# A change to a kernel

A Trainium2 kernel in Tile for eight cores. Each change is traced through the code before it is run; then its result is given, and at the end why.

## The inputs

From the reference program:

~~~python
kernel_name = 'mk_macaron_d1_jaxref_r8_4e8ae1'
~~~

The reference program's inputs, by name, type and shape, before any split over the cores:

~~~text
L0_attn_x: bfloat16 [4, 512, 128]
L0_attn_in_proj_w: bfloat16 [512, 128]
L0_attn_conv_w: bfloat16 [256, 1, 4]
L0_attn_conv_b: bfloat16 [256]
L0_attn_x_proj_w: bfloat16 [40, 256]
L0_attn_dt_proj_w: bfloat16 [256, 8]
L0_attn_dt_proj_b: bfloat16 [256]
L0_attn_A_log: bfloat16 [256, 16]
L0_attn_D: bfloat16 [256]
L0_attn_out_proj_w: bfloat16 [128, 256]
L0_ffn_gate_w: bfloat16 [8, 128]
L0_ffn_w1: bfloat16 [8, 512, 128]
L0_ffn_w2: bfloat16 [8, 128, 512]
L0_ffn_w3: bfloat16 [8, 512, 128]
~~~

## The kernel

This version passes the check below.

~~~python
from itertools import zip_longest
from concourse import mybir
import concourse.bass as bass
F32 = mybir.dt.float32
BF = mybir.dt.bfloat16
I32 = mybir.dt.int32
U32 = mybir.dt.uint32
AF = mybir.ActivationFunctionType
OP = mybir.AluOpType
AX = mybir.AxisListType
ET = mybir.EngineType
ALL8 = [list(range(8))]
def input_shard_spec():
    return {
        "L0_attn_x": (("core_a", "core_b"), "hbm", None),
        "L0_attn_A_log": ("hbm", None),
        "L0_attn_dt_proj_w": ("hbm", None),
        "L0_attn_dt_proj_b": ("hbm",),
        "L0_attn_D": ("hbm",),
    }
def weave(*gens):
    for _ in zip_longest(*gens):
        pass
def run(gen):
    for _ in gen:
        pass
def kernel(tc, ins, outs):
    nc = tc.nc
    ins = {k: v[(slice(None),) * len(v.shape)] for k, v in ins.items()}
    with tc.sbuf_pool(name="w", bufs=1) as wp, tc.sbuf_pool(name="a", bufs=1) as ap, \
            tc.sbuf_pool(name="d", bufs=3) as dp, tc.psum_pool(name="ps", bufs=1) as ps:
        with tc.manual_schedule(engines={ET.PE, ET.Activation, ET.DVE, ET.SP}):
            body(tc, nc, ins, outs, wp, ap, dp, ps)
def body(tc, nc, ins, outs, wp, ap, dp, ps):
    V, S, G, T = nc.vector, nc.scalar, nc.gpsimd, nc.tensor
    def pbank(tag="h", bufs=4, dt=F32, shape=(128, 512)):
        return ps.tile(list(shape), dt, name="ps_" + tag, tag=tag, bufs=bufs)
    def mbank(dt=F32, shape=(128, 512)):
        return pbank(tag="m", bufs=1, dt=dt, shape=shape)
    def ybank(shape=(128, 512)):
        return pbank(tag="y", bufs=1, shape=shape)
    def abank(shape=(128, 512)):
        return pbank(tag="acc", bufs=2, shape=shape)
    pool_ops = []
    x_bf = ap.tile([128, 2, 128], BF, name="x_bf")
    gw = wp.tile([8, 128], BF, name="gw")
    w1T = wp.tile([128, 1, 4096], BF, name="w1T")
    w3T = wp.tile([128, 1, 4096], BF, name="w3T")
    w2T = wp.tile([128, 4, 1024], BF, name="w2T")
    w1f = ins["L0_ffn_w1"].rearrange("e f h -> (e f) h")
    w3f = ins["L0_ffn_w3"].rearrange("e f h -> (e f) h")
    w2f = ins["L0_ffn_w2"].rearrange("e h f -> (e h) f")
    alog = wp.tile([128, 16], BF, name="alog")
    ipn = wp.tile([128, 4, 128], BF, name="ipn")
    opn = wp.tile([128, 256], BF, name="opn")
    xpn = wp.tile([32, 256], BF, name="xpn")
    xp8 = wp.tile([8, 256], BF, name="xp8")
    dtw = wp.tile([128, 8], BF, name="dtw")
    cw = wp.tile([128, 2, 4], BF, name="cw")
    vec = wp.tile([128, 4], BF, name="vec")
    def ld1(dst, src, a, b):
        nc.sync.dma_start_transpose(out=dst[:, :, a * 512:b * 512], in_=src[a * 512:b * 512])
    def ld2(a, b):
        nc.sync.dma_start_transpose(out=w2T[:, :, a * 128:b * 128], in_=w2f[a * 128:b * 128])
    nc.sync.dma_start(out=x_bf[:], in_=ins["L0_attn_x"].rearrange("b (j p) c -> p (b j) c", p=128))
    nc.scalar.dma_start(out=gw[:], in_=ins["L0_ffn_gate_w"])
    nc.scalar.dma_start(out=alog[:], in_=ins["L0_attn_A_log"])
    ld1(w1T, w1f, 0, 2)
    ld1(w3T, w3f, 0, 2)
    nc.sync.dma_start(out=ipn[:], in_=ins["L0_attn_in_proj_w"].rearrange("(c p) h -> p c h", p=128))
    nc.sync.dma_start(out=cw[:], in_=ins["L0_attn_conv_w"].rearrange("(c p) o k -> p c (o k)", p=128))
    ld2(0, 2)
    ld1(w1T, w1f, 2, 5)
    ld1(w3T, w3f, 2, 5)
    nc.sync.dma_start(out=dtw[:], in_=ins["L0_attn_dt_proj_w"])
    nc.sync.dma_start(out=xpn[:], in_=ins["L0_attn_x_proj_w"][8:40])
    nc.sync.dma_start(out=xp8[:], in_=ins["L0_attn_x_proj_w"][0:8])
    ld1(w1T, w1f, 5, 8)
    ld2(2, 5)
    nc.sync.dma_start(out=opn[:], in_=ins["L0_attn_out_proj_w"])
    nc.sync.dma_start(out=vec[:, 0:2], in_=ins["L0_attn_conv_b"].rearrange("(c p) -> p c", p=128))
    ld1(w3T, w3f, 5, 8)
    nc.sync.dma_start(out=vec[:, 2:3], in_=ins["L0_attn_dt_proj_b"].rearrange("(p o) -> p o", o=1))
    nc.sync.dma_start(out=vec[:, 3:4], in_=ins["L0_attn_D"].rearrange("(p o) -> p o", o=1))
    ld2(5, 8)
    S.preload_act_table_set("natural_log_exp_and_others")
    eps_t = wp.tile([128, 1], F32, name="eps_t")
    V.memset(eps_t[:], 1e-5)
    ones = wp.tile([128, 1], BF, name="ones")
    V.memset(ones[:], 1.0)
    onesf = wp.tile([128, 1], F32, name="onesf")
    V.memset(onesf[:], 1.0)
    xin = ap.tile([128, 515], BF, name="xin")
    V.memset(xin[:, 0:3], 0.0)
    pid_v = V.partition_id()
    b2 = V.snap((pid_v // 2) * 2)
    half = V.snap(pid_v % 2)
    oth = V.snap(1 - half)
    vhs = (half, oth)
    idb = wp.tile([128, 128], BF, name="idb")
    idf = wp.tile([128, 128], F32, name="idf")
    G.affine_select(out=idf[:], in_=onesf[:].broadcast_to([128, 128]), compare_op=OP.is_equal, fill=0.0, base=0,
                    pattern=[[-1, 128]], channel_multiplier=1)
    V.tensor_copy(idb[:], idf[:])
    iota8 = wp.tile([128, 8], F32, name="iota8")
    G.iota(iota8[:], pattern=[[1, 8]], base=0, channel_multiplier=0, allow_small_or_imprecise_dtypes=True)
    def g_stats(xt, js, mv):
        st = dp.tile([128, 2, 6], F32, name="st", tag="st")
        for j in js:
            V.bn_stats(st[:, j, :], xt[:, j, :])
        yield
        for j in js:
            V.bn_aggr(mv[:, j, :], st[:, j, :])
        yield
    def g_rstd_dve(mv, r, js):
        jl = slice(js[0], js[-1] + 1)
        n = len(js)
        v = dp.tile([128, n, 1], F32, name="v", tag="v")
        V.tensor_scalar(v[:], mv[:, jl, 1:2], 1e-5, None, OP.add)
        yield
        yb = dp.tile([128, n, 1], I32, name="yb", tag="yb")
        V.tensor_scalar(yb[:], v[:].bitcast(I32), 1, None, OP.logical_shift_right)
        yield
        yi = dp.tile([128, n, 1], I32, name="yi", tag="yi")
        V.tensor_scalar(yi[:], yb[:], -1.0, 1597463007.0, OP.mult, OP.add)
        yield
        y = yi[:].bitcast(F32)
        for it in range(2):
            t1 = dp.tile([128, n, 1], F32, name="t1", tag="t1")
            V.scalar_tensor_tensor(t1[:], y, -0.5, y, OP.mult, OP.mult)
            yield
            t2 = dp.tile([128, n, 1], F32, name="t2", tag="t2")
            V.tensor_tensor(t2[:], t1[:], v[:], OP.mult)
            yield
            yn = r[:, jl, :] if it == 1 else dp.tile([128, n, 1], F32, name="yn", tag="yn")[:]
            V.scalar_tensor_tensor(yn, t2[:], 1.5, y, OP.add, OP.mult)
            y = yn
            yield
    def rstd_act(mv, r, js):
        jl = slice(js[0], js[-1] + 1)
        lv = dp.tile([128, len(js), 1], F32, name="lv", tag="lv")
        S.activation(lv[:], mv[:, jl, 1:2], AF.Ln, bias=eps_t[:])
        S.activation(r[:, jl, :], lv[:], AF.Exp, scale=-0.5)
    def apply_ln(out, xt, mv, r, j):
        V.tensor_scalar(out[:, j, :], xt[:, j, :], mv[:, j, 0:1], r[:, j, :], OP.subtract, OP.mult)
    class F:
        pass
    def ffn_state():
        f = F()
        f.mv = ap.tile([128, 2, 2], F32, name="mv", tag="mv", bufs=2)
        f.r = ap.tile([128, 2, 1], F32, name="r", tag="r", bufs=2)
        f.xn = ap.tile([128, 2, 128], F32, name="xn", tag="xn", bufs=2)
        f.xnT = ap.tile([128, 2, 128], BF, name="xnT", tag="xnT", bufs=2)
        f.xnTf = ap.tile([128, 2, 128], F32, name="xnTf", tag="xnTf", bufs=2)
        f.wt = ap.tile([128, 2, 8], F32, name="wt", tag="wt", bufs=2)
        return f
    def transp(f, js):
        jl = slice(js[0], js[-1] + 1)
        pt = mbank(shape=(128, len(js), 128))
        for k, j in enumerate(js):
            T.transpose(pt[:, k, :], f.xn[:, j, :], idf[:])
        S.copy(f.xnT[:, jl, :], pt[:])
        V.tensor_copy(f.xnTf[:, jl, :], pt[:])
    def g_gate(f, js):
        n = len(js)
        jl = slice(js[0], js[-1] + 1)
        sp = mbank(shape=(128, n, 8))
        for k, j in enumerate(js):
            T.matmul(sp[:, k, :], f.xnTf[:, j, :], gT[:], start=True, stop=True)
        def tl(name, shape, dt=F32):
            return dp.tile([128] + list(shape), dt, name=name, tag="g_" + name, bufs=2)
        s = tl("s", (n, 8))
        V.tensor_copy(s[:], sp[:])
        yield
        top = tl("top", (n, 8))
        idx = tl("idx", (n, 8), U32)
        for k in range(n):
            V.max(top[:, k, :], s[:, k, :])
        yield
        for k in range(n):
            V.max_index(idx[:, k, :], top[:, k, :], s[:, k, :])
        SH = [128, n, 2, 8]
        tk = top[:, :, 0:2].unsqueeze(3).broadcast_to(SH)
        d = tl("d", (n, 2, 8))
        V.tensor_tensor(d[:], tk, top[:].unsqueeze(2).broadcast_to(SH), OP.subtract)
        yield
        ab = tl("ab", (n, 8))
        V.scalar_tensor_tensor(ab[:], top[:], -1.0, top[:], OP.mult, OP.max)
        th = tl("th", (n, 2, 8))
        S.activation(th[:], d[:], AF.Tanh, scale=0.5)
        yield
        idxf = tl("idxf", (n, 2))
        V.tensor_copy(idxf[:], idx[:, :, 0:2])
        fac = tl("fac", (n, 2, 8))
        V.tensor_tensor(fac[:], tk, ab[:].unsqueeze(2).broadcast_to(SH), OP.max)
        yield
        oh = tl("oh", (n, 2, 8))
        V.tensor_tensor(oh[:], iota8[:].unsqueeze(1).unsqueeze(1).broadcast_to(SH),
                        idxf[:].unsqueeze(3).broadcast_to(SH), OP.is_equal)
        keep = tl("keep", (n, 2, 8))
        V.scalar_tensor_tensor(keep[:], fac[:], 0.02, d[:], OP.mult, OP.is_ge)
        yield
        den = tl("den", (n, 2, 8))
        V.tensor_scalar(den[:], th[:], 1.0, -0.5, OP.add, OP.mult)
        V.memset(keep[:, :, 1, 0:1], 0.0)
        yield
        V.reciprocal(den[:], den[:])
        num = tl("num", (n, 2, 8))
        V.scalar_tensor_tensor(num[:], th[:], 1.0, keep[:], OP.subtract, OP.mult)
        yield
        ee = tl("ee", (n, 2, 8))
        V.tensor_tensor(ee[:], num[:], den[:], OP.mult)
        yield
        ssum = tl("ssum", (n, 2))
        V.tensor_reduce(ssum[:], ee[:], AX.X, OP.add)
        yield
        V.reciprocal(ssum[:], ssum[:])
        yield
        wk = tl("wk", (n, 2, 8))
        V.tensor_tensor(wk[:], oh[:], ssum[:].unsqueeze(3).broadcast_to(SH), OP.mult)
        yield
        V.tensor_tensor(f.wt[:, jl, :], wk[:, :, 0, :], wk[:, :, 1, :], OP.add)
        yield
    def unit_h1(f, e, j):
        h1 = pbank()
        for c in range(4):
            T.matmul(h1[:, c * 128:(c + 1) * 128], w1T[:, 0, e * 512 + c * 128:e * 512 + (c + 1) * 128],
                     f.xnT[:, j, :], start=True, stop=True)
        s1 = ap.tile([128, 512], BF, name="s1", tag="s1", bufs=16)
        S.activation(s1[:], h1[:], AF.Silu)
        return s1
    def unit_h3(e, rhs, s1, on_pool):
        h3 = pbank()
        for c in range(4):
            T.matmul(h3[:, c * 128:(c + 1) * 128], w3T[:, 0, e * 512 + c * 128:e * 512 + (c + 1) * 128],
                     rhs, start=True, stop=True)
        hh = ap.tile([128, 512], BF, name="hh", tag="hh", bufs=8)
        if on_pool:
            t3 = dp.tile([128, 512], BF, name="t3", tag="t3")
            S.copy(t3[:], h3[:])
            pool_ops.append(G.tensor_tensor(hh[:], t3[:], s1[:], OP.mult))
        else:
            V.tensor_tensor(hh[:], h3[:], s1[:], OP.mult)
        return hh
    def unit_y(e, hh, y, start, stop):
        for c in range(4):
            T.matmul(y, hh[:, c * 128:(c + 1) * 128], w2T[:, c, e * 128:(e + 1) * 128],
                     start=start and c == 0, stop=stop and c == 3)
    def warm(src, n):
        wpst = ybank()
        for _ in range(n):
            T.matmul(wpst[:], idb[:], src, start=True, stop=True)
    idb4 = idb[:].unsqueeze(1).broadcast_to([128, 4, 128])
    f = ffn_state()
    run(g_stats(x_bf, (0, 1), f.mv))
    rstd_act(f.mv, f.r, (0, 1))
    An = wp.tile([128, 16], F32, name="An")
    S.activation(An[:], alog[:], AF.Exp)
    S.preload_act_table_set("silu_and_others")
    gps = mbank(dt=BF, shape=(128, 8))
    T.transpose(gps[:], gw[:], idb[:8, :8])
    warm(idb4, 5)
    gT = wp.tile([128, 8], F32, name="gT")
    V.tensor_copy(gT[:], gps[:])
    for j in range(2):
        apply_ln(f.xn, x_bf, f.mv, f.r, j)
    transp(f, (0, 1))
    warm(idb4, 1)
    Ab = wp.tile([128, 16], BF, name="Ab")
    V.tensor_scalar(Ab[:], An[:], -1.0, None, OP.mult)
    R = wp.tile([128, 16, 8, 16], BF, name="R")
    RA = wp.tile([128, 16, 8, 16], BF, name="RA")
    for dst, src in ((R, ones[:].unsqueeze(1).broadcast_to([128, 128, 16])),
                     (RA, Ab[:].unsqueeze(1).broadcast_to([128, 128, 16]))):
        G.affine_select(out=dst[:].rearrange("p i a s -> p (i a) s"), in_=src, compare_op=OP.is_equal, fill=0.0, base=0,
                        pattern=[[-1, 128], [0, 16]], channel_multiplier=1)
    E0 = wp.tile([128, 248], BF, name="E0")
    G.affine_select(out=E0[:], in_=ones[:].broadcast_to([128, 248]), compare_op=OP.is_ge, fill=0.0, base=16 * 120,
                    pattern=[[-16, 248]], channel_multiplier=1)
    last_g = G.affine_select(out=E0[:], in_=E0[:], compare_op=OP.is_ge, fill=0.0, base=15 - 16 * 120,
                             pattern=[[16, 248]], channel_multiplier=-1)
    vecf = wp.tile([128, 4], F32, name="vecf")
    cwo = wp.tile([128, 2, 4], F32, name="cwo")
    wcn = wp.tile([128, 2, 4, 128], BF, name="wcn")
    ipz = wp.tile([128, 1, 128], BF, name="ipz")
    wc = wp.tile([128, 2, 4, 128], BF, name="wc")
    wz = wp.tile([128, 128], BF, name="wz")
    opT = wp.tile([128, 2, 128], BF, name="opT")
    xpT = wp.tile([128, 2, 32], BF, name="xpT")
    wB = wp.tile([128, 2, 8, 16], BF, name="wB")
    wC = wp.tile([128, 2, 8, 16], BF, name="wC")
    dtwT = wp.tile([8, 128], BF, name="dtwT")
    wdt = wp.tile([128, 2, 128], BF, name="wdt")
    dD = wp.tile([128, 128], BF, name="dD")
    def g_prep1():
        V.tensor_copy(ipz[:], ipn[:, bass.ds(half + 2, 1), :])
        for c in range(2):
            V.tensor_copy(cwo[:, c:c + 1, :], cw[:, bass.ds(vhs[c], 1), :])
        yield
        for c in range(2):
            for k in range(4):
                V.tensor_scalar(wcn[:, c:c + 1, k, :], ipn[:, bass.ds(vhs[c], 1), :], cwo[:, c, k:k + 1], None, OP.mult)
                if k % 2:
                    yield
    def g_prep2():
        for c in range(2):
            tp = mbank(dt=BF)
            for k in range(4):
                T.transpose(tp[:, k * 128:(k + 1) * 128], wcn[:, c, k, :], idb[:])
            V.tensor_copy(wc[:, c].rearrange("p k f -> p (k f)"), tp[:])
            yield
        tp = mbank(dt=BF, shape=(128, 3, 128))
        T.transpose(tp[:, 0], ipz[:, 0, :], idb[:])
        V.tensor_copy(wz[:], tp[:, 0])
        yield
        tp = mbank(dt=BF, shape=(128, 2, 32))
        for c in range(2):
            T.transpose(tp[:, c], xpn[:, c * 128:(c + 1) * 128], idb[:32, :32])
        V.tensor_copy(xpT[:], tp[:])
        yield
        dps = mbank(dt=BF, shape=(8, 128))
        T.transpose(dps[:], dtw[:], idb[:])
        V.tensor_copy(dtwT[:], dps[:])
        yield
        for c in range(2):
            V.tensor_copy(wB[:, c], xpT[:, bass.ds(vhs[c], 1), 0:16].broadcast_to([128, 8, 16]))
            V.tensor_copy(wC[:, c], xpT[:, bass.ds(vhs[c], 1), 16:32].broadcast_to([128, 8, 16]))
        yield
        wps2 = mbank(shape=(128, 2, 128))
        for c in range(2):
            T.matmul(wps2[:, c, :], xp8[:, c * 128:(c + 1) * 128], dtwT[:], start=True, stop=True)
        for c in range(2):
            V.tensor_copy(wdt[:, c:c + 1, :], wps2[:, bass.ds(vhs[c], 1), :])
        yield
        tp = mbank(dt=BF, shape=(128, 2, 128))
        for c in range(2):
            T.transpose(tp[:, c], opn[:, c * 128:(c + 1) * 128], idb[:])
        V.tensor_copy(opT[:], tp[:])
        yield
        for c in range(2):
            V.tensor_copy(vecf[:, c:c + 1], vec[:, bass.ds(vhs[c], 1)])
        V.tensor_copy(vecf[:, 2:4], vec[:, 2:4])
        V.tensor_scalar(dD[:], idb[:], vecf[:, 3:4], None, OP.mult)
        yield
    def g_ffn(f, resid, out, units, pool_set, look, side_steps, fill=None):
        gg = g_gate(f, (0, 1))
        next(gg)
        def chain():
            if fill is not None:
                yield from fill
            yield from gg
        side = chain()
        s1, tick = {}, 0
        todo = []
        ybanks, ycount, ycols = {}, {}, {}
        accs, acnt = {}, {0: 0, 1: 0}
        state = {"side": True, "nb": 0}
        outq = []
        def step_side(n):
            for _ in range(n):
                if state["side"] and next(side, "end") == "end":
                    state["side"] = False
        def do_y(e, j, hh):
            key = (j, e // 4)
            if key not in ybanks:
                if state["nb"] >= 2:
                    step_side(100)
                    flush_scale()
                ybanks[key] = ybank((128, 4, 128)) if state["nb"] % 2 == 0 else mbank(shape=(128, 4, 128))
                state["nb"] += 1
            unit_y(e, hh, ybanks[key][:, e % 4], True, True)
            ycount[key] = ycount.get(key, 0) + 1
            if ycount[key] == 4:
                todo.append((tick + 1, "scale", key, lambda: do_scale(key)))
        def do_scale(key):
            j, q = key
            if state["side"]:
                todo.append((tick + 1, "scale", key, lambda: do_scale(key)))
                return
            sc = ap.tile([128, 4, 128], BF, name="sc", tag="sc", bufs=3)
            V.tensor_tensor(sc[:], ybanks[key][:], f.wt[:, j, 4 * q:4 * q + 4].unsqueeze(2).broadcast_to([128, 4, 128]), OP.mult)
            todo.append((tick + 2, "acc", key, lambda: do_acc(key, sc)))
        def do_acc(key, sc):
            j, q = key
            if j not in accs:
                accs[j] = abank((128, 128))
            for k in range(4):
                T.matmul(accs[j][:], idb[:], sc[:, k, :], start=acnt[j] == 0, stop=acnt[j] == 7)
                acnt[j] += 1
            if acnt[j] == 8:
                V.tensor_tensor(out[:, j, :], accs[j][:], resid[:, j, :], OP.add)
                outq.append(j)
        def flush_scale():
            for it in [i for i in todo if i[1] == "scale"]:
                todo.remove(it)
                it[3]()
        def service(force=False):
            for it in sorted([i for i in todo if force or i[0] <= tick], key=lambda i: i[0]):
                todo.remove(it)
                it[3]()
        for n in range(-look, len(units)):
            m = n + look
            if m < len(units):
                s1[units[m]] = unit_h1(f, *units[m])
            if n < 0:
                step_side(side_steps)
                continue
            tick += 1
            e, j = units[n]
            on_pool = n in pool_set
            hh = unit_h3(e, f.xnT[:, j, :], s1[e, j], on_pool)
            todo.append((tick + (4 if on_pool else 2), "y", (e, j), lambda e=e, j=j, hh=hh: do_y(e, j, hh)))
            service()
            step_side(side_steps)
            while outq:
                yield outq.pop(0)
        step_side(100)
        while todo:
            tick += 1
            service()
            while outq:
                yield outq.pop(0)
    x1 = ap.tile([128, 2, 128], F32, name="x1")
    grp = lambda a, b: [(e, j) for e in range(a, b) for j in range(2)]
    for q in g_ffn(f, x_bf, x1, grp(0, 8), (1, 4, 7, 10, 12), 3, 2, g_prep1()):
        pass
    tc.hold_ready_signals(ALL8, pool_ops[-1].ins)
    xn2 = ap.tile([128, 2, 128], BF, name="xn2")
    mine = ap.tile([128, 2, 128], BF, name="mine")
    every = ap.tile([128, 2, 8, 128], BF, name="every")
    def exchange(pairs, after):
        with tc.collective(replica_groups=ALL8, shared_outs=[d for d, _ in pairs], sems=len(pairs)) as cc:
            ns = []
            for q, (dst, src) in enumerate(pairs):
                ns.append(cc.remote_dma_broadcast_einops(dst, src, remote_sem=cc.sems[q], repeat="R p f -> S p R f"))
            for q, (dst, src) in enumerate(pairs):
                cc.wait_inc(cc.sems[q], ns[q], acquire=[dst])
                after(q)
    S.preload_act_table_set("natural_log_exp_and_others")
    mv2 = ap.tile([128, 2, 2], F32, name="mv", tag="mv", bufs=2)
    r2 = ap.tile([128, 2, 1], F32, name="r", tag="r", bufs=2)
    run(g_stats(x1, (0, 1), mv2))
    rstd_act(mv2, r2, (0, 1))
    S.preload_act_table_set("silu_and_others")
    pt2 = mbank(dt=BF, shape=(128, 2, 128))
    for j in range(2):
        apply_ln(xn2, x1, mv2, r2, j)
        T.transpose(pt2[:, j], xn2[:, j, :], idb[:])
    V.tensor_copy(mine[:], pt2[:])
    def put_xin(j):
        V.tensor_copy(xin[:, 3:515].rearrange("p (r j t) -> p r j t", r=2, j=2)[:, :, j, :],
                      every[:, j, bass.ds(b2, 2), :])
    run(g_prep2())
    warm(mine[:].rearrange("p j t -> p (j t)").unsqueeze(1).broadcast_to([128, 2, 256]), 4)
    exchange([(every[:, j], mine[:, j, :]) for j in range(2)], put_xin)
    u = ap.tile([128, 2, 512], BF, name="u")
    sz = ap.tile([128, 512], BF, name="sz")
    dt_ = ap.tile([128, 512], BF, name="dt_")
    dtu = ap.tile([128, 512], BF, name="dtu")
    Br = ap.tile([128, 512], BF, name="Br")
    Cr = ap.tile([128, 512], BF, name="Cr")
    yg = ap.tile([128, 2, 2, 128], BF, name="yg")
    zp = pbank()
    T.matmul(zp[:], wz[:], xin[:, 3:515], start=True, stop=True)
    S.activation(sz[:], zp[:], AF.Silu)
    for c in range(2):
        up = pbank()
        for k in range(4):
            T.matmul(up[:], wc[:, c, k, :], xin[:, k:k + 512], start=(k == 0), stop=(k == 3))
        S.activation(u[:, c, :], up[:], AF.Silu, bias=vecf[:, c:c + 1])
    dtp, bps, cps, yp = pbank(), pbank(), ybank(), abank()
    for c in range(2):
        for p_, w_ in ((dtp, wdt[:, c, :]), (bps, wB[:, c].rearrange("p a b -> p (a b)")),
                       (cps, wC[:, c].rearrange("p a b -> p (a b)"))):
            T.matmul(p_[:], w_, u[:, c, :], start=(c == 0), stop=(c == 1))
    S.activation(dt_[:], dtp[:], AF.Softplus, bias=vecf[:, 2:3])
    V.tensor_copy(Br[:], bps[:])
    V.tensor_tensor(dtu[:], dt_[:], u[:, 0, :], OP.mult)
    V.tensor_copy(Cr[:], cps[:])
    T.matmul(yp[:], dD[:], u[:, 0, :], start=True, stop=False)
    S.preload_act_table_set("natural_log_exp_and_others")
    with tc.manual_schedule(engines={ET.Pool}):
        dBs, hss, dAs = {}, {}, {}
        ON_POOL = (3, 6, 9)
        pend = []
        def hc(i):
            hC = dp.tile([128, 512], BF, name="hC", tag="hC", bufs=8)
            if i in ON_POOL:
                G.tensor_tensor(hC[:], hss[i][:], Cr[:], OP.mult)
                pend.append((i + 10, i, hC))
            else:
                V.tensor_tensor(hC[:], hss[i][:], Cr[:], OP.mult)
                pend.append((i + 6, i, hC))
        nmm = 0
        for i in range(24):
            if i < 16:
                p1 = pbank()
                T.matmul(p1[:], RA[:, i].rearrange("p a b -> p (a b)"), dt_[:], start=True, stop=True)
                warm(dt_[:], 1)
                p2 = pbank()
                T.matmul(p2[:], R[:, i].rearrange("p a b -> p (a b)"), dtu[:], start=True, stop=True)
                dA = dp.tile([128, 512], F32, name="dA", tag="dA", bufs=8)
                dAs[i] = dA
                dB = dp.tile([128, 512], BF, name="dB", tag="dB", bufs=8)
                dBs[i] = dB
                S.activation(dA[:], p1[:], AF.Exp)
                if i == 0:
                    V.tensor_tensor(dB[:], p2[:], Br[:], OP.mult)
                else:
                    dx = dp.tile([128, 512], BF, name="dx", tag="dx", bufs=6)
                    S.copy(dx[:], p2[:])
                    G.tensor_tensor(dB[:], dx[:], Br[:], OP.mult)
            if 1 <= i <= 16:
                hs = dp.tile([128, 512], BF, name="hs", tag="hs", bufs=8)
                V.tensor_tensor_scan(hs[:], dAs[i - 1][:], dBs[i - 1][:], 0.0, OP.mult, OP.add)
                hss[i - 1] = hs
            if i >= 2 and i - 2 < 16 and i - 2 not in ON_POOL:
                hc(i - 2)
            if i >= 6 and i - 6 in ON_POOL:
                hc(i - 6)
            for it in [q for q in pend if q[0] <= i]:
                pend.remove(it)
                nmm += 1
                T.matmul(yp[:], E0[:, 120 - 8 * it[1]:248 - 8 * it[1]], it[2][:], start=False, stop=(nmm == 16))
    assert nmm == 16
    for j in range(2):
        V.tensor_tensor(yg[:, j], yp[:].rearrange("p (r j t) -> p r j t", r=2, j=2)[:, :, j, :],
                        sz[:].rearrange("p (r j t) -> p r j t", r=2, j=2)[:, :, j, :], OP.mult)
    yall = ap.tile([128, 2, 8, 256], BF, name="yall")
    yo = ap.tile([128, 2, 2, 128], BF, name="yo")
    x2 = ap.tile([128, 2, 128], F32, name="x2")
    x3 = ap.tile([128, 2, 128], BF, name="x3")
    f = ffn_state()
    ygf = yg[:].rearrange("p j r t -> p (j r t)")
    warm(ygf, 5)
    def out_proj(j):
        V.tensor_copy(yo[:, j].unsqueeze(2), yall[:, j, bass.ds(b2, 2), :].rearrange("p c (r t) -> p c r t", r=2)[:, :, bass.ds(half, 1), :])
        op_ = pbank(shape=(128, 128))
        for c in range(2):
            T.matmul(op_[:], yo[:, j, c, :], opT[:, c, :], start=(c == 0), stop=(c == 1))
        V.tensor_tensor(x2[:, j, :], op_[:], x1[:, j, :], OP.add)
        run(g_stats(x2, (j,), f.mv))
        if j == 0:
            warm(ygf, 2)
    exchange([(yall[:, j], yg[:, j].rearrange("p r t -> p (r t)")) for j in range(2)], out_proj)
    warm(ygf, 4)
    rstd_act(f.mv, f.r, (0, 1))
    S.preload_act_table_set("silu_and_others")
    for j in range(2):
        apply_ln(f.xn, x2, f.mv, f.r, j)
    transp(f, (0, 1))
    warm(ygf, 1)
    fin = ap.tile([128, 2, 8, 128], BF, name="fin")
    ov = outs[0][:, :, :].rearrange("b (h j p) c -> j p (b h) c", j=2, h=2)
    col = lambda j, a, b: [(e, j) for e in range(a, b)]
    for j in g_ffn(f, x2, x3, col(0, 0, 8) + col(1, 0, 8), (1, 3, 6, 9, 12), 3, 2):
        def store(q):
            nc.sync.dma_start(out=ov[j], in_=fin[:, j])
        exchange([(fin[:, j], x3[:, j, :])], store)
~~~

## The check

Each version is built for the chip and then run in the instruction-level simulator with its race detector on. The run must end, and the outputs must be finite and agree with the reference within bounds. A version can fail by a data race, a semaphore race, a deadlock, NaN or inf, wrong values, a read of memory that it has not written, or a refusal by the build. The simulator fills memory that was never written with NaN and refuses most reads of bytes that still belong to an earlier tile. Tile gives a tile its slot at its first write; tiles of one tag take their slots in the order in which the code first writes them, while other ready work may be reordered; a deadlock over slots is found when the kernel is built.

## Change 1, to the kernel above

~~~diff
--- before.py
+++ after.py
@@ -42,6 +42,8 @@
     def abank(shape=(128, 512)):
         return pbank(tag="acc", bufs=2, shape=shape)
     pool_ops = []
+    def abank_bf(shape):
+        return pbank(tag="acc", bufs=2, dt=BF, shape=shape)
     x_bf = ap.tile([128, 2, 128], BF, name="x_bf")
     gw = wp.tile([8, 128], BF, name="gw")
     w1T = wp.tile([128, 1, 4096], BF, name="w1T")
@@ -303,6 +305,97 @@
                 if k % 2:
                     yield
     def g_prep2():
+        tp = abank_bf((128, 8, 128))
+        for c in range(2):
+            for k in range(4):
+                T.transpose(tp[:, c * 4 + k], wcn[:, c, k, :], idb[:])
+        V.tensor_copy(wc[:].rearrange("p c k f -> p (c k f)"), tp[:].rearrange("p a f -> p (a f)"))
+        yield
+        tp = abank_bf((128, 512))
+        T.transpose(tp[:, 0:128], ipz[:, 0, :], idb[:])
+        T.transpose(tp[:8, 128:256], dtw[:], idb[:])
+        for c in range(2):
+            T.transpose(tp[:, 256 + c * 32:288 + c * 32], xpn[:, c * 128:(c + 1) * 128], idb[:32, :32])
+        V.tensor_copy(wz[:], tp[:, 0:128])
+        V.tensor_copy(dtwT[:], tp[:8, 128:256])
+        yield
+        V.tensor_copy(xpT[:].rearrange("p c f -> p (c f)"), tp[:, 256:320])
+        wps2 = abank((128, 2, 128))
+        for c in range(2):
+            T.matmul(wps2[:, c, :], xp8[:, c * 128:(c + 1) * 128], dtwT[:], start=True, stop=True)
+        for c in range(2):
+            V.tensor_copy(wdt[:, c:c + 1, :], wps2[:, bass.ds(vhs[c], 1), :])
+        yield
+        for c in range(2):
+            V.tensor_copy(wB[:, c], xpT[:, bass.ds(vhs[c], 1), 0:16].broadcast_to([128, 8, 16]))
+            V.tensor_copy(wC[:, c], xpT[:, bass.ds(vhs[c], 1), 16:32].broadcast_to([128, 8, 16]))
+        yield
+    def prep3():
+        tp = mbank(dt=BF, shape=(128, 2, 128))
+        for c in range(2):
+            T.transpose(tp[:, c], opn[:, c * 128:(c + 1) * 128], idb[:])
+        V.tensor_copy(opT[:], tp[:])
+        for c in range(2):
+            V.tensor_copy(vecf[:, c:c + 1], vec[:, bass.ds(vhs[c], 1)])
+        V.tensor_copy(vecf[:, 2:4], vec[:, 2:4])
+        V.tensor_scalar(dD[:], idb[:], vecf[:, 3:4], None, OP.mult)
+    def warm(src, n):
+        wpst = ybank()
+        for _ in range(n):
+            T.matmul(wpst[:], idb[:], src, start=True, stop=True)
+    idb4 = idb[:].unsqueeze(1).broadcast_to([128, 4, 128])
+    f = ffn_state()
+    run(g_stats(x_bf, (0, 1), f.mv))
+    rstd_act(f.mv, f.r, (0, 1))
+    An = wp.tile([128, 16], F32, name="An")
+    S.activation(An[:], alog[:], AF.Exp)
+    S.preload_act_table_set("silu_and_others")
+    gps = mbank(dt=BF, shape=(128, 8))
+    T.transpose(gps[:], gw[:], idb[:8, :8])
+    warm(idb4, 5)
+    gT = wp.tile([128, 8], F32, name="gT")
+    V.tensor_copy(gT[:], gps[:])
+    for j in range(2):
+        apply_ln(f.xn, x_bf, f.mv, f.r, j)
+    transp(f, (0, 1))
+    warm(idb4, 1)
+    Ab = wp.tile([128, 16], BF, name="Ab")
+    V.tensor_scalar(Ab[:], An[:], -1.0, None, OP.mult)
+    R = wp.tile([128, 16, 8, 16], BF, name="R")
+    RA = wp.tile([128, 16, 8, 16], BF, name="RA")
+    for dst, src in ((R, ones[:].unsqueeze(1).broadcast_to([128, 128, 16])),
+                     (RA, Ab[:].unsqueeze(1).broadcast_to([128, 128, 16]))):
+        G.affine_select(out=dst[:].rearrange("p i a s -> p (i a) s"), in_=src, compare_op=OP.is_equal, fill=0.0, base=0,
+                        pattern=[[-1, 128], [0, 16]], channel_multiplier=1)
+    E0 = wp.tile([128, 248], BF, name="E0")
+    G.affine_select(out=E0[:], in_=ones[:].broadcast_to([128, 248]), compare_op=OP.is_ge, fill=0.0, base=16 * 120,
+                    pattern=[[-16, 248]], channel_multiplier=1)
+    last_g = G.affine_select(out=E0[:], in_=E0[:], compare_op=OP.is_ge, fill=0.0, base=15 - 16 * 120,
+                             pattern=[[16, 248]], channel_multiplier=-1)
+    vecf = wp.tile([128, 4], F32, name="vecf")
+    cwo = wp.tile([128, 2, 4], F32, name="cwo")
+    wcn = wp.tile([128, 2, 4, 128], BF, name="wcn")
+    ipz = wp.tile([128, 1, 128], BF, name="ipz")
+    wc = wp.tile([128, 2, 4, 128], BF, name="wc")
+    wz = wp.tile([128, 128], BF, name="wz")
+    opT = wp.tile([128, 2, 128], BF, name="opT")
+    xpT = wp.tile([128, 2, 32], BF, name="xpT")
+    wB = wp.tile([128, 2, 8, 16], BF, name="wB")
+    wC = wp.tile([128, 2, 8, 16], BF, name="wC")
+    dtwT = wp.tile([8, 128], BF, name="dtwT")
+    wdt = wp.tile([128, 2, 128], BF, name="wdt")
+    dD = wp.tile([128, 128], BF, name="dD")
+    def g_prep1():
+        V.tensor_copy(ipz[:], ipn[:, bass.ds(half + 2, 1), :])
+        for c in range(2):
+            V.tensor_copy(cwo[:, c:c + 1, :], cw[:, bass.ds(vhs[c], 1), :])
+        yield
+        for c in range(2):
+            for k in range(4):
+                V.tensor_scalar(wcn[:, c:c + 1, k, :], ipn[:, bass.ds(vhs[c], 1), :], cwo[:, c, k:k + 1], None, OP.mult)
+                if k % 2:
+                    yield
+    def g_prep2():
         for c in range(2):
             tp = mbank(dt=BF)
             for k in range(4):
@@ -342,13 +435,13 @@
         V.tensor_copy(vecf[:, 2:4], vec[:, 2:4])
         V.tensor_scalar(dD[:], idb[:], vecf[:, 3:4], None, OP.mult)
         yield
-    def g_ffn(f, resid, out, units, pool_set, look, side_steps, fill=None):
+    def g_ffn(f, resid, out, units, pool_set, look, side_steps, fill=((), ())):
         gg = g_gate(f, (0, 1))
         next(gg)
         def chain():
-            if fill is not None:
-                yield from fill
+            yield from fill[0]
             yield from gg
+            yield from fill[1]
         side = chain()
         s1, tick = {}, 0
         todo = []
@@ -396,8 +489,9 @@
                 it[3]()
         def service(force=False):
             for it in sorted([i for i in todo if force or i[0] <= tick], key=lambda i: i[0]):
-                todo.remove(it)
-                it[3]()
+                if it in todo:
+                    todo.remove(it)
+                    it[3]()
         for n in range(-look, len(units)):
             m = n + look
             if m < len(units):
@@ -409,7 +503,7 @@
             e, j = units[n]
             on_pool = n in pool_set
             hh = unit_h3(e, f.xnT[:, j, :], s1[e, j], on_pool)
-            todo.append((tick + (4 if on_pool else 2), "y", (e, j), lambda e=e, j=j, hh=hh: do_y(e, j, hh)))
+            todo.append((tick + (3 if on_pool else 2), "y", (e, j), lambda e=e, j=j, hh=hh: do_y(e, j, hh)))
             service()
             step_side(side_steps)
             while outq:
@@ -422,7 +516,9 @@
                 yield outq.pop(0)
     x1 = ap.tile([128, 2, 128], F32, name="x1")
     grp = lambda a, b: [(e, j) for e in range(a, b) for j in range(2)]
-    for q in g_ffn(f, x_bf, x1, grp(0, 8), (1, 4, 7, 10, 12), 3, 2, g_prep1()):
+    for q in g_ffn(f, x_bf, x1, [(0, 0), (1, 0), (0, 1), (1, 1), (2, 0), (3, 0), (2, 1), (3, 1),
+                                   (4, 0), (4, 1), (5, 0), (6, 0), (7, 0), (5, 1), (6, 1), (7, 1)],
+                   (1, 4, 6, 9, 11, 13), 3, 3, (g_prep1(), g_prep2())):
         pass
     tc.hold_ready_signals(ALL8, pool_ops[-1].ins)
     xn2 = ap.tile([128, 2, 128], BF, name="xn2")
@@ -436,6 +532,7 @@
             for q, (dst, src) in enumerate(pairs):
                 cc.wait_inc(cc.sems[q], ns[q], acquire=[dst])
                 after(q)
+    warm(idb4, 6)
     S.preload_act_table_set("natural_log_exp_and_others")
     mv2 = ap.tile([128, 2, 2], F32, name="mv", tag="mv", bufs=2)
     r2 = ap.tile([128, 2, 1], F32, name="r", tag="r", bufs=2)
@@ -450,8 +547,8 @@
     def put_xin(j):
         V.tensor_copy(xin[:, 3:515].rearrange("p (r j t) -> p r j t", r=2, j=2)[:, :, j, :],
                       every[:, j, bass.ds(b2, 2), :])
-    run(g_prep2())
-    warm(mine[:].rearrange("p j t -> p (j t)").unsqueeze(1).broadcast_to([128, 2, 256]), 4)
+    prep3()
+    warm(mine[:].rearrange("p j t -> p (j t)").unsqueeze(1).broadcast_to([128, 2, 256]), 5)
     exchange([(every[:, j], mine[:, j, :]) for j in range(2)], put_xin)
     u = ap.tile([128, 2, 512], BF, name="u")
     sz = ap.tile([128, 512], BF, name="sz")
~~~

### Trace

1. The diff, hunk by hunk.
 - Hunk 1 adds `abank_bf`: BF tiles in PSUM tag "acc" (2 slots).
 - Hunk 2 adds a new body under the first `def g_prep2():`, then `prep3`. It follows with a second copy of the code from `def warm` through `g_prep1` and a second `def g_prep2():` header, after which the old body continues.
 - Hunk 3 makes `fill` a pair: `fill[0]`, gate, `fill[1]`.
 - Hunk 4 adds `if it in todo` to `service`.
 - Hunk 5 makes pool units' y due at tick+3 instead of +4.
 - Hunk 6 gives the first FFN a new unit order, pool set, `side_steps` 3, and `(g_prep1(), g_prep2())`.
 - Hunk 7 adds `warm(idb4, 6)` (tag "y").
 - Hunk 8 replaces `run(g_prep2())` with `prep3()` and makes a warm count 5.

2. Which `g_prep2` runs? The added lines place the new body first. A second `def g_prep2():` then sits directly above the context lines `for c in range(2): tp = mbank(dt=BF)`. Both defs are at the same level in `body`, and the call comes after both. The name is therefore bound to the old body, which allocates from tag "m". The "acc" version is dead code, and `abank_bf` is never called.

3. The repeated setup: does it fail on its own? `f = ffn_state()` runs twice; tags `mv`, `r`, `xn`, `xnT`, `xnTf` have 2 slots each, and the second state takes the second slots. `An`, `gT`, `Ab`, `R`, `RA`, `E0` are created twice from a `bufs=1` pool. If the name is the tag, the second write waits for the first tile's release, and the first tile's accessors all come earlier in code order. The first `R` has one Pool write and no reader. The first `vecf`, `wcn`, `wc` and the rest are never written, so they take no slot. Closures read the rebound names: `g_gate` reads the second `gT`, which the second `V.tensor_copy(gT[:], gps[:])` writes. The "m" tiles here are `gps`, `pt`, `gps`, `pt`, and each is copied out by DVE or ACT before the next one is first written. No cycle arises here.

4. Activation tables in the second copy: `rstd_act` uses Ln and Exp after a preload of the silu set. The Trainium skill says a compiler pass puts a load before every activation that needs one, so this costs time, not values. The builder's own handling of a preload is not printed, and the verdict does not rest on it.

5. Side-chain length in the first FFN. `g_prep1` has 1 + 4 = 5 yields. `g_gate`, after the `next(gg)` that copies `s`, has 12 left: top, d, th, fac, keep, den, num, ee, ssum, its reciprocal, wk, wt. The old `g_prep2` has 9: wc twice, wz, xpT, dtwT, wB/wC, wdt, opT, vecf. The k-th side step runs to the k-th yield. Steps 1-5 are `g_prep1`, 6-17 the gate, 18-26 `g_prep2`; step 27 clears `state["side"]`.

6. Placement of those steps. n = -3, -2, -1 take 3 each, so 9 are done. After n=0: 12; n=1: 15; n=2: 18; n=3: 21. Before n=4, steps 18 to 21 have finished both wc halves, wz and xpT. Each is an "m" tile written by PE and read out by DVE in the same step, so the slot returns. Is tag "m" clear before n=4? The gate's `sp` was copied to `s` in the first `next(gg)`, so yes.

7. Placement of the y products.
 - Unit 0 (0,0), tick 1, is due at 3, served at n=2. Key (0,0) is new with `nb`=0, giving `ybank`; `nb` becomes 1.
 - Unit 1 (1,0) is in the pool set: tick 2 + 3 = 5. Unit 2 (0,1): tick 3 + 2 = 5. Both are served at n=4, tick 5.
 - Unit 1 reuses key (0,0). Unit 2 has key (1,0), new with `nb`=1. The test `state["nb"] >= 2` is false, so nothing drains the side chain.
 - `ybanks[key]` becomes `mbank(shape=(128, 4, 128))`. `unit_y` writes its column 0, taking the single "m" slot.

8. What must happen before that slot returns? Key (1,0) needs four products: (0,1), (1,1), (2,1), (3,1). Unit 3 is due at tick 6 (n=5), unit 6 (2,1, pool) at tick 7+3=10, unit 7 (3,1) at tick 10. Only then does `do_scale` get queued, and it re-queues itself while `state["side"]` holds. The slot's last readers and writers are thus emitted at n=5 or later.

9. What does the side chain do right after n=4's service? `step_side(3)` runs steps 22, 23, 24. Step 22 is `dps = mbank(dt=BF, shape=(8, 128))`, then `T.transpose(dps[:], dtw[:], idb[:])`. This first write needs the one "m" slot, held by the y tile of key (1,0). PE and DVE are listed in `manual_schedule`, so their emission order stands. The transpose sits on PE ahead of the `unit_y` matmuls of (1,1), (2,1), (3,1). `V.tensor_copy(dtwT[:], dps[:])` sits on DVE ahead of the scale `V.tensor_tensor(sc[:], ybanks[key][:], ...)`. The transpose waits for the scale and the later matmuls; those wait behind the transpose. That is a cycle.

10. Could a reorder break it? Tiles of one tag are first written in code order: y(1,0), then `dps`. The remaining matmuls into y(1,0) follow the transpose on the same in-order PE. Could the slot be released after the first partial product? A release depends on all accessors of the tile, and the later `unit_y` writes name the same object. The cycle stays. In the old code `g_prep2` ran after the FFN, when no y tile held "m".

11. Remaining places. The service guard only skips entries already removed by `flush_scale`, and closes. Would `step_side(100)` at the third key have helped? That key is (0,1), first met with unit (4,0), after n=4, so it is too late. A third-key drain would also put `g_prep2`'s steps in front of the scale. `prep3` rewrites `opT`, `vecf`, `dD` with the values the old body already wrote, as tracked write-after-write. The added `warm` calls write "y" tiles with no reader, after the FFN's scales, and close.

12. Forecast: step 22 of the side chain asks for the only "m" slot while a y tile still needing later PE and DVE work holds it. This is certain from emission order and independent of timing, and a slot deadlock is found at build, before any value is computed. No earlier fault was found in the duplicated setup, so the version should fail by deadlock.

Verdict before the run: it deadlocks (chance of passing: 4 in 100).

### Result

The version deadlocked.

~~~text
concourse.bass_interp.DeadlockException: Deadlock detected!
Tile ps_m_454 (needed by I-455, InstMatmult from kernel.py::415) is waiting for a slot of tag 'm' of pool 'ps' (bufs=1); all of that tag's slots are held by ps_m_449.
If the tiles on a line above must be live at the same time, raise bufs= for their tag or give some of them another tag.
Core 0, ins I-456, InstTensorCopy from kernel.py::416 deadlocked waiting for instruction I-455, InstMatmult from kernel.py::415 to complete in instruction I-456
Core 0, ins I-457, InstTensorCopy from kernel.py::419 deadlocked waiting for instruction I-456, InstTensorCopy from kernel.py::416 to start in instruction I-457
Core 0, ins I-458, InstTensorCopy from kernel.py::420 deadlocked waiting for instruction I-457, InstTensorCopy from kernel.py::419 to start in instruction I-458
Core 0, ins I-459, InstTensorCopy from kernel.py::419 deadlocked waiting for instruction I-458, InstTensorCopy from kernel.py::420 to start in instruction I-459
Core 0, ins I-460, InstTensorCopy from kernel.py::420 deadlocked waiting for instruction I-459, InstTensorCopy from kernel.py::419 to start in instruction I-460
Core 0, ins I-462, InstMatmult from kernel.py::424 deadlocked waiting for instruction I-456, InstTensorCopy from kernel.py::416 to complete in instruction I-462
Core 0, ins I-462, InstMatmult from kernel.py::424 deadlocked waiting for instruction I-455, InstMatmult from kernel.py::415 to start in instruction I-462
Core 0, ins I-463, InstMatmult from kernel.py::424 deadlocked waiting for instruction I-456, InstTensorCopy from kernel.py::416 to complete in instruction I-463
Core 0, ins I-463, InstMatmult from kernel.py::424 deadlocked waiting for instruction I-462, InstMatmult from kernel.py::424 to start in instruction I-463
Core 0, ins I-463, InstMatmult from kernel.py::424 deadlocked waiting for instruction I-455, InstMatmult from /op
~~~

## Trying a fix

Steps 2 and 9 hold: the later `def g_prep2():` makes `ps_m_454`, written by I-455, wait for `ps_m_449` in tag 'm' (bufs=1). The repair here is to bind the "acc" body; removing the pasted second block does, and removes its repeated setup, the same slip.

~~~diff
--- before.py
+++ after.py
@@ -340,100 +340,4 @@
         V.tensor_copy(vecf[:, 2:4], vec[:, 2:4])
         V.tensor_scalar(dD[:], idb[:], vecf[:, 3:4], None, OP.mult)
-    def warm(src, n):
-        wpst = ybank()
-        for _ in range(n):
-            T.matmul(wpst[:], idb[:], src, start=True, stop=True)
-    idb4 = idb[:].unsqueeze(1).broadcast_to([128, 4, 128])
-    f = ffn_state()
-    run(g_stats(x_bf, (0, 1), f.mv))
-    rstd_act(f.mv, f.r, (0, 1))
-    An = wp.tile([128, 16], F32, name="An")
-    S.activation(An[:], alog[:], AF.Exp)
-    S.preload_act_table_set("silu_and_others")
-    gps = mbank(dt=BF, shape=(128, 8))
-    T.transpose(gps[:], gw[:], idb[:8, :8])
-    warm(idb4, 5)
-    gT = wp.tile([128, 8], F32, name="gT")
-    V.tensor_copy(gT[:], gps[:])
-    for j in range(2):
-        apply_ln(f.xn, x_bf, f.mv, f.r, j)
-    transp(f, (0, 1))
-    warm(idb4, 1)
-    Ab = wp.tile([128, 16], BF, name="Ab")
-    V.tensor_scalar(Ab[:], An[:], -1.0, None, OP.mult)
-    R = wp.tile([128, 16, 8, 16], BF, name="R")
-    RA = wp.tile([128, 16, 8, 16], BF, name="RA")
-    for dst, src in ((R, ones[:].unsqueeze(1).broadcast_to([128, 128, 16])),
-                     (RA, Ab[:].unsqueeze(1).broadcast_to([128, 128, 16]))):
-        G.affine_select(out=dst[:].rearrange("p i a s -> p (i a) s"), in_=src, compare_op=OP.is_equal, fill=0.0, base=0,
-                        pattern=[[-1, 128], [0, 16]], channel_multiplier=1)
-    E0 = wp.tile([128, 248], BF, name="E0")
-    G.affine_select(out=E0[:], in_=ones[:].broadcast_to([128, 248]), compare_op=OP.is_ge, fill=0.0, base=16 * 120,
-                    pattern=[[-16, 248]], channel_multiplier=1)
-    last_g = G.affine_select(out=E0[:], in_=E0[:], compare_op=OP.is_ge, fill=0.0, base=15 - 16 * 120,
-                             pattern=[[16, 248]], channel_multiplier=-1)
-    vecf = wp.tile([128, 4], F32, name="vecf")
-    cwo = wp.tile([128, 2, 4], F32, name="cwo")
-    wcn = wp.tile([128, 2, 4, 128], BF, name="wcn")
-    ipz = wp.tile([128, 1, 128], BF, name="ipz")
-    wc = wp.tile([128, 2, 4, 128], BF, name="wc")
-    wz = wp.tile([128, 128], BF, name="wz")
-    opT = wp.tile([128, 2, 128], BF, name="opT")
-    xpT = wp.tile([128, 2, 32], BF, name="xpT")
-    wB = wp.tile([128, 2, 8, 16], BF, name="wB")
-    wC = wp.tile([128, 2, 8, 16], BF, name="wC")
-    dtwT = wp.tile([8, 128], BF, name="dtwT")
-    wdt = wp.tile([128, 2, 128], BF, name="wdt")
-    dD = wp.tile([128, 128], BF, name="dD")
-    def g_prep1():
-        V.tensor_copy(ipz[:], ipn[:, bass.ds(half + 2, 1), :])
-        for c in range(2):
-            V.tensor_copy(cwo[:, c:c + 1, :], cw[:, bass.ds(vhs[c], 1), :])
-        yield
-        for c in range(2):
-            for k in range(4):
-                V.tensor_scalar(wcn[:, c:c + 1, k, :], ipn[:, bass.ds(vhs[c], 1), :], cwo[:, c, k:k + 1], None, OP.mult)
-                if k % 2:
-                    yield
-    def g_prep2():
-        for c in range(2):
-            tp = mbank(dt=BF)
-            for k in range(4):
-                T.transpose(tp[:, k * 128:(k + 1) * 128], wcn[:, c, k, :], idb[:])
-            V.tensor_copy(wc[:, c].rearrange("p k f -> p (k f)"), tp[:])
-            yield
-        tp = mbank(dt=BF, shape=(128, 3, 128))
-        T.transpose(tp[:, 0], ipz[:, 0, :], idb[:])
-        V.tensor_copy(wz[:], tp[:, 0])
-        yield
-        tp = mbank(dt=BF, shape=(128, 2, 32))
-        for c in range(2):
-            T.transpose(tp[:, c], xpn[:, c * 128:(c + 1) * 128], idb[:32, :32])
-        V.tensor_copy(xpT[:], tp[:])
-        yield
-        dps = mbank(dt=BF, shape=(8, 128))
-        T.transpose(dps[:], dtw[:], idb[:])
-        V.tensor_copy(dtwT[:], dps[:])
-        yield
-        for c in range(2):
-            V.tensor_copy(wB[:, c], xpT[:, bass.ds(vhs[c], 1), 0:16].broadcast_to([128, 8, 16]))
-            V.tensor_copy(wC[:, c], xpT[:, bass.ds(vhs[c], 1), 16:32].broadcast_to([128, 8, 16]))
-        yield
-        wps2 = mbank(shape=(128, 2, 128))
-        for c in range(2):
-            T.matmul(wps2[:, c, :], xp8[:, c * 128:(c + 1) * 128], dtwT[:], start=True, stop=True)
-        for c in range(2):
-            V.tensor_copy(wdt[:, c:c + 1, :], wps2[:, bass.ds(vhs[c], 1), :])
-        yield
-        tp = mbank(dt=BF, shape=(128, 2, 128))
-        for c in range(2):
-            T.transpose(tp[:, c], opn[:, c * 128:(c + 1) * 128], idb[:])
-        V.tensor_copy(opT[:], tp[:])
-        yield
-        for c in range(2):
-            V.tensor_copy(vecf[:, c:c + 1], vec[:, bass.ds(vhs[c], 1)])
-        V.tensor_copy(vecf[:, 2:4], vec[:, 2:4])
-        V.tensor_scalar(dD[:], idb[:], vecf[:, 3:4], None, OP.mult)
-        yield
     def g_ffn(f, resid, out, units, pool_set, look, side_steps, fill=((), ())):
         gg = g_gate(f, (0, 1))
~~~

The side chain now has 5 + 12 + 4 yields, so step 22 ends it at n=4. `g_prep2` takes only "acc" tiles, each copied out before any scale can queue an accumulator for those two slots. The third and fourth y keys come at ticks 11 and 13, after the scales that free "y" and "m". The remaining risk is the packed transpose bank, first run here: its views are disjoint and its 2 KiB fill one bank. Chance of passing: 89 in 100.

The patched version passed the check.

The pass confirms that the later body was the fault and that the "acc" body runs inside the first FFN, in the simulator and not on a chip. The patch cures the fault; it adds no order and gives up only repeated setup. The packed transpose bank held, though no run tested it, or the `service` guard, alone. Deleting just the second `def g_prep2():` with its body would also unhook the "m" tiles; that was not run.

## Why change 1 failed

The deciding rule, that a tile's first write waits while every slot of its tag is held, is in the message. That PE and DVE keep the written order comes from `manual_schedule`, so the wait cannot be passed by the y tile's later matmuls and scale.

On a chip. The build stops while the instructions are being ordered, so no program exists and nothing reaches a chip.

The trace in hindsight. The forecast was right, and steps 2 and 9 decided it. Step 11's "after the FFN's scales" holds only for the `warm` calls after the FFN, as the repeated setup also adds two that run before it. The message leaves step 10 no reorder that frees the slot.

Step 3 leaned on an if about default tags, and step 4 on unprinted builder behaviour. Neither appears in the message, and the patched version lacks the duplicate, so its values were never run. Step 11's `prep3` call and its `warm` calls after the FFN stand in the patched version, which passed. There `prep3` is the first to write `opT`, `vecf` and `dD`, so the rewrite that step 11 describes was never run.

To carry over. When a diff repeats a function header, find which body the name is bound to at the call. When a generator moves into an interleaved loop, check at each step whether every slot of a tag it takes is held by tiles whose remaining accesses are emitted later on the same engines, where the written order is kept.
